# A change to a kernel

A Trainium2 kernel in raw Bass. Each change is traced through the code before it is run; then its result is given, and at the end why.

## The inputs

From the reference program:

~~~python
kernel_name = 'mk_adj_resnorm_d1_adj_r2_3b1262'
_drawn_inputs = setup_inputs
def setup_inputs(seed: int=0):
    np.random.seed(seed)
    _w = jnp.asarray
    def _rec_inputs():
        import jax
        import jax.numpy as jnp
        _gk = jax.random.key(seed)
        x = -0.0002928 + 1 * jax.random.normal(jax.random.fold_in(_gk, 1), (16, 512, 256), jnp.float32)
        _w = (1.0 + jnp.arange(512, dtype=jnp.float32)) ** (-0.5)
        _w = _w / _w.mean()
        _pij = jnp.clip(0.015625 * _w[:, None] * _w[None, :], 0.0, 1.0)
        _a = jax.random.uniform(jax.random.fold_in(_gk, 2), (16, 512, 512)) < _pij
        _a = jnp.logical_or(_a, jnp.swapaxes(_a, -1, -2))
        _a = jnp.logical_or(_a, jnp.eye(512, dtype=bool))
        _af = _a.astype(jnp.float32)
        _af = _af * jax.random.uniform(jax.random.fold_in(_gk, 3), (16, 512, 512), jnp.float32, 0.05, 1)
        adj = _af
        return (x, adj)
    x, adj = _rec_inputs()
    def _L0_gnn_setup():
        import jax, jax.numpy as jnp
        import numpy as np
        B, N, DIN, DOUT, K = (4, 1024, 256, 256, 3)
        key = jax.random.key(seed)
        ks = jax.random.split(key, 8)
        X = jax.random.normal(ks[0], (B, N, DIN), dtype=jnp.float32)
        A = jax.random.uniform(ks[1], (B, N, N), dtype=jnp.float32)
        Wv = jax.random.normal(ks[2], (DIN, DOUT), dtype=jnp.float32) * 0.02
        bv = jax.random.normal(ks[3], (DOUT,), dtype=jnp.float32) * 0.02
        aw = jax.random.normal(ks[4], (2 * DOUT, 1), dtype=jnp.float32) * 0.05
        ab = jax.random.normal(ks[5], (1,), dtype=jnp.float32) * 0.05
        Wk = jax.random.normal(ks[6], (K, DIN, DOUT), dtype=jnp.float32) * 0.02
        bk = jax.random.normal(ks[7], (K, DOUT), dtype=jnp.float32) * 0.02
        return {'X': X, 'A': A, 'Wv': Wv, 'bv': bv, 'aw': aw, 'ab': ab, 'Wk': Wk, 'bk': bk}
    _L0_gnn_all = _L0_gnn_setup()
    _L0_gnn_in = {k: v for k, v in _L0_gnn_all.items() if k in ('Wv', 'bv', 'aw', 'ab', 'Wk', 'bk')}
    del _L0_gnn_all
    return {'x': x, 'adj': adj, 'L0_gnn_Wv': _L0_gnn_in['Wv'], 'L0_gnn_bv': _L0_gnn_in['bv'], 'L0_gnn_aw': _L0_gnn_in['aw'], 'L0_gnn_ab': _L0_gnn_in['ab'], 'L0_gnn_Wk': _L0_gnn_in['Wk'], 'L0_gnn_bk': _L0_gnn_in['bk']}
def setup_inputs(seed=0):
    import zlib
    import numpy as np
    out = dict(_drawn_inputs(seed))
    spreads = {}
    factors = {'L0_gnn_Wv': 4.355, 'L0_gnn_bv': 23.591, 'L0_gnn_aw': 4.428}
    for name, (base, spread) in spreads.items():
        noise = np.random.default_rng([zlib.crc32(name.encode()), seed]).standard_normal(out[name].shape)
        drawn = base * np.exp(spread * noise) if base else spread * noise
        out[name] = jnp.asarray(drawn.astype(out[name].dtype))
    for name, factor in factors.items():
        out[name] = (out[name] * factor).astype(out[name].dtype)
    return out
~~~

## The kernel

This version passes the check below. Parts that the changes do not touch are left out, as marked.

~~~python
from contextlib import ExitStack
import concourse.bass as bass
from concourse import mybir
ALU = mybir.AluOpType
ACT = mybir.ActivationFunctionType
F32 = mybir.dt.float32
F32R = mybir.dt.float32r
P = 128
ROWSUM_EPS = 1e-12
LN_EPS = 1e-5
PAR = 2
WARM_UP = 22
SQUARE = 32
def build(nc, xT, adjT, x, WvT, a_bv, Wk, bk, si_row, out):
    G, N, D = x.shape
    NB = N // P
    KB = D // P
    STEPS = Wk.shape[0]
    assert NB == 4 and KB == 2 and STEPS == 3 and G % 2 == 0 and G >= 8
    HD = D // 2
    PW = HD + 2
    CW = D + PW
    SC = D + HD
    WA = 2 * D
    U1 = D + 2
    PAIR = NB // 2
    HALF = N // 2
# ... lines 28 to 36 stand in the diff
        return g4 - 4 * PAR + n
    with ExitStack() as ctx:
        def sb(name, shape, dt=F32):
# ... lines 40 to 55 left out
        bias_row = sb("bias_row", [P, 2, PW])
        ident = sb("ident", [P, P])
        xT_raw = sb("xT_raw", [P, KB, N])
# ... lines 59 to 64 left out
        x_in = sb("x_in", [P, NB, D])
        c_one = [sb(f"c_one{u}", [P, NB, CW]) for u in range(PAR)]
        c_two = sb("c_two", [P, NB, CW])
        snap = [sb(f"snap{r}", [P, CW]) for r in range(2)]
        u_two = [sb(f"u_two{r}", [P, CW]) for r in range(2)]
        g0s = [sb(f"g0s{u}", [P, NB, 2, PW]) for u in range(PAR)]
        factors = [sb(f"factors{u}", [P, NB, 2]) for u in range(PAR)]
# ... lines 72 to 98 left out
        res_t = sb("res", [P, NB, D])
        t_raw = c_two
        x1_raw = s_raw[:, :, :].rearrange("p (k q) n -> p k (q n)", k=KB)
        h = w_raw[:, :, :, :].rearrange("p k h c -> p (k h c)")[:, 0:NB * D].rearrange("p (b d) -> p b d", b=NB)
        y_last = s_raw
        x_last = xT_raw[:, :, :].rearrange("p k (b d) -> p (k b) d", d=D)
        res_last = adj_in[0][:, 0:2, :].rearrange("p k (b d) -> p (k b) d", d=D)
# ... lines 106 to 111 stand in the diff
            return s_lo[0] if is_last(g4) else v_lo_t
        def y_of(g4):
            return y_last if is_last(g4) else y_t
        def x_in_of(g4):
            return x_last if is_last(g4) else x_in
# ... lines 117 to 130 left out
        xT_loaded = [sem(f"xT_loaded{u}") for u in range(PAR)]
        adj_loaded = [sem(f"adj_loaded{u}") for u in range(PAR)]
        x_loaded = sem("x_loaded")
        stored = sem("stored")
# ... lines 135 to 150 left out
        x_split = sem("x_split")
        s_summed = sem("s_summed")
# ... lines 153 to 172 left out
        g2_ready = sem("g2_ready")
        g0s_ready = sem("g0s_ready")
        z_done = sem("z_done")
        si_turned = sem("si_turned")
        si_row_stored = sem("si_row_stored")
        si_spread = sem("si_spread")
        factors_done = sem("factors_done")
        ones_ready = sem("ones_ready")
        exp_done = sem("exp_done")
# ... lines 182 to 191 left out
        h_done = sem("h_done")
# ... lines 193 to 198 left out
        res_ready = sem("res_ready")
# ... lines 200 to 205 left out
        last_stored = sem("last_stored")
        last_x_loaded = sem("last_x_loaded")
        block = ctx.enter_context(nc.Block())
        LAST = G - 1
        LOOP_FROM, LOOP_TO = 3, G - 5
        PAIR4 = 4 * PAR
        def loads(g4, u):
            return 2 * g4 + 16 - 8 * u
        @block.sync
        def _(sp):
# ... lines 216 to 235 stand in the diff
                if not isinstance(g4, int) or g4 > 4:
                    sp.wait_ge(exp_done, g4)
                sp.dma_start(si_wide[:, :], si_row.to_broadcast([P, N])).then_inc(si_spread, 16)
# ... lines 239 to 243 left out
            sp.dma_start(xT_raw[:, :, HALF:N], xT_of[0, 0][:, :, HALF:N]).then_inc(xT_loaded[0], 16)
            sp.wait_ge(zeroed, 1)
            sp.dma_start(bias_parts[0:STEPS, :, 0:HD], bk.rearrange("s (h n) -> s h n", h=2)).then_inc(rows_loaded, 16)
            load_xT(0, 4, 1, first=True)
            load_adj(0, 0, 0)
            load_adj(0, 4, 1)
# ... lines 250 to 279 stand in the diff
        def _(pool):
            nc.gpsimd.memset(bias_parts[:, :, :], 0.0).then_inc(zeroed, 1)
# ... lines 282 to 315 left out
            def sum_x(g4, u):
# ... lines 317 to 354 left out
            def low_g2(g4, u, half):
                rows = slice(2 * half, 2 * half + 2)
                pool.wait_ge(g2h_ready, fast(g4, 4 - 2 * half))
                nc.gpsimd.tensor_tensor(g2_lo[u][:, rows, :], c_two[:, rows, 0:D], g2_hi[u][:, rows, 0:D].bitcast(F32),
                                        ALU.subtract).then_inc(g2_ready, 2)
# ... lines 360 to 366 left out
            def norm(g4, half):
                rows = slice(2 * half, 2 * half + 2)
                n = done(g4, 2 * half + 2)
                pool.wait_ge(dev_done, n)
                nc.gpsimd.tensor_scalar(var_eps[:, rows], dev_sum[:, rows], 1.0 / D, LN_EPS, ALU.mult, ALU.add)\
                    .then_inc(eps_done, 2)
                if half == 0 and (not isinstance(g4, int) or g4 > 0):
                    pool.wait_ge(res_ready, g4)
                pool.wait_ge(eps_done, n)
                nc.gpsimd.tensor_tensor(rstd[:, rows], var_eps[:, rows], minus_half[:, :], ALU.pow)\
                    .then_inc(rstd_done, 2)
                pool.wait_ge(mean_done, n)
                pool.wait_ge(rstd_done, n)
                nc.gpsimd.tensor_tensor(shift[:, rows], minus_mean[:, rows], rstd[:, rows], ALU.mult)\
                    .then_inc(norm_ready, 2)
            sum_weights()
            low_x(4, 1)
            sum_x(8, 0)
# ... lines 385 to 400 stand in the diff
                low_g2(g4 + 8, u, 1)
# ... lines 402 to 410 stand in the diff
            with pool.Fori(4 * LOOP_FROM, 4 * LOOP_TO, PAIR4) as pair4:
# ... lines 412 to 418 stand in the diff
            mean(LAST4 - 8, 1)
            norm(LAST4 - 8, 0)
            norm(LAST4 - 8, 1)
            for half in range(2):
                mean(LAST4 - 4, half)
                norm(LAST4 - 4, half)
# ... lines 425 to 441 left out
        def _(pe):
            def products_a(g4, u, blocks, k_tiles=range(KB)):
                for b in blocks:
                    if isinstance(g4, int) and g4 == LAST4 and b < 2:
                        pe.wait_ge(c21_done, fast(LAST4, 2 * b - 2))
                        pe.wait_ge(x_split, done(LAST4, 4))
                    elif b >= 2 or g4 >= 4:
                        pe.wait_ge(g2_ready, done(g4, b - 1))
                    rows = slice(b * P, (b + 1) * P)
                    for k in k_tiles:
                        bank = ps_a[:, b % 2, :].rearrange("p (h d) -> p h d", h=2)
                        nc.tensor.matmul(bank, xT_hi[u][:, k, rows], w_hi[:, k, :, 0:D], start=k == 0, stop=False)
                        nc.tensor.matmul(bank, xT_hi[u][:, k, rows], w_lo[:, k, :, 0:D], start=False, stop=False)
                        end = nc.tensor.matmul(bank, xT_lo[u][:, k, rows], w_hi[:, k, :, 0:D], start=False,
                                               stop=k == KB - 1)
                    if KB - 1 in k_tiles:
                        end.then_inc(wa_done, 1)
            def products_b(g4, u, b, start=False):
                if g4 == 0 and b % 2 == 0:
                    pe.wait_ge(x_split, done(g4, b + 2))
                elif b == 0:
                    pe.wait_ge(x_split, done(g4, 4))
                if g4 == LAST4 and b < 2:
                    pe.wait_ge(c12_done, fast(LAST4, 2 * b - 2))
                elif g4 == LAST4:
                    pe.wait_ge(g0s_ready, done(g4, b - 1))
                elif g4 > 0:
                    pe.wait_ge(g0s_ready, done(g4, b - 3))
                rows = slice(b * P, (b + 1) * P)
                bank = (ps_u[:, b, 0:2 * PW] if start else ps_b[:, b % 2, 0:2 * PW]).rearrange("p (h c) -> p h c", h=2)
# ... lines 472 to 481 left out
            def m1(g4, u, r):
                if r == 0:
                    pe.wait_ge(x_split, done(g4, 4))
                if isinstance(g4, int) and g4 == 8:
                    pe.wait_ge(g2_ready, done(4, 3 + r))
                else:
                    pe.wait_ge(c21_done, fast(g4, 2 * r - 2))
                three(ps_a[:, r, 0:CW], quarter(xT_hi[u], 0, 0, r), quarter(xT_lo[u], 0, 0, r), w_hi[:, 0, 0, :],
# ... lines 490 to 495 stand in the diff
                three(ps_b[:, r, 0:CW], quarter(xT_hi[u], 0, 1, r), quarter(xT_lo[u], 0, 1, r), w_hi[:, 1, 0, :],
                      w_lo[:, 1, 0, :], start=True).then_inc(m2_done, 2)
            def m6(g4, u, r):
                if r == 0:
                    pe.wait_ge(s_ready, fast(g4, 4))
                    if isinstance(g4, int) and g4 == 8:
                        pe.wait_ge(t_ready, 4)
                pe.wait_ge(snap1_ready, fast(g4, 2 * r + 2))
                three(ps_a[:, r, 0:CW], combo(s_hi[u], 1, r), combo(s_lo[u], 1, r), t_hi[:, 1, :], t_lo[:, 1, :])\
                    .then_inc(m6_done, 2)
            def m5(g4, u, r):
                pe.wait_ge(c11_done, fast(g4, 2 * r + 2))
                three(ps_b[:, r, 0:CW], combo(s_hi[u], 0, r), combo(s_lo[u], 0, r), t_hi[:, 0, :], t_lo[:, 0, :],
                      start=True).then_inc(m5_done, 2)
            def m7(g4, u, r):
                pe.wait_ge(snap2_ready, fast(g4, 2 * r + 2))
                three(ps_a[:, r, 0:CW], combo(s_hi[u], 2, r), combo(s_lo[u], 2, r), t_hi[:, 2, :], t_lo[:, 2, :])\
                    .then_inc(m7_done, 2)
            def m4(g4, u, r):
                pe.wait_ge(snap3_ready, fast(g4, 2 * r + 2))
                three(ps_a[:, r, 0:CW], quarter(xT_hi[u], 1, 1, r), quarter(xT_lo[u], 1, 1, r), t_hi[:, 3, :],
                      t_lo[:, 3, :]).then_inc(m4_done, 2)
            def m3(g4, u, r):
                pe.wait_ge(c22_done, fast(g4, 2 * r + 2))
                three(ps_b[:, r, 0:CW], combo(s_hi[u], 3, r), combo(s_lo[u], 3, r), w_hi[:, 1, 1, :], w_lo[:, 1, 1, :])\
                    .then_inc(m3_done, 2)
            def spread_first_si():
                pe.wait_ge(g0s_ready, 4)
# ... lines 524 to 527 left out
            def apply_1(g4, u, b, sources=range(NB), bank=None):
# ... lines 529 to 534 left out
                bank = ps_u[:, b, :] if bank is None else bank
                blockwise = isinstance(g4, int) and g4 in (0, 4, LAST4)
# ... lines 537 to 551 left out
            def apply_2(g4, u, b, sources=range(NB)):
                pe.wait_ge(v_ready, done(g4, max(sources) + 1))
                bank = ps_u[:, b, 0:D]
                cols = slice(b * P, (b + 1) * P)
                v_hi, v_lo = v_hi_of(g4), v_lo_of(g4)
                for j in sources:
                    nc.tensor.matmul(bank, al_hi[u][:, j, cols], v_hi[:, j, :], start=j == 0, stop=False)
                    nc.tensor.matmul(bank, al_hi[u][:, j, cols], v_lo[:, j, :], start=False, stop=False)
                    end = nc.tensor.matmul(bank, al_lo[u][:, j, cols], v_hi[:, j, :], start=False,
                                           stop=j == NB - 1)
                if NB - 1 in sources:
                    end.then_inc(t2_done, 1)
            ALL = range(NB)
# ... lines 565 to 612 left out
            for b in ALL:
                apply_1(0, 0, b, sources=ALL[:2])
            for b in ALL:
                apply_1(0, 0, b, sources=ALL[2:])
            def both(m, g4, u):
                m(g4, u, 0)
# ... lines 619 to 630 stand in the diff
            apply_1(4, 1, 0)
            both(m3, 8, 0)
            apply_1(4, 1, 1)
            apply_1(4, 1, 2)
            both(m1, 12, 1)
            apply_1(4, 1, 3)
            def step(g4, u, fast_next=True):
# ... lines 638 to 653 left out
            for g in range(1, LOOP_FROM):
                step(4 * g, g % 2)
            with pe.Fori(4 * LOOP_FROM, 4 * LOOP_TO, PAIR4) as pair4:
                step(pair4, 1)
                step(pair4 + 4, 0)
# ... lines 659 to 675 stand in the diff
                    apply_2(ONE, 0, b, sources)
            free_banks = [ps_b[:, 0, :], ps_b[:, 1, :], ps_a[:, 0, :], ps_a[:, 1, :]]
            pe.wait_ge(g0s_ready, 4 * G)
            for sources in (ALL[:2], ALL[2:]):
                for b in ALL[:2]:
# ... lines 681 to 684 left out
            for b in ALL[:3]:
                pe.wait_ge(h_done, done(ONE, b + 1))
# ... lines 687 to 689 left out
            pe.wait_ge(h_done, done(ONE, 4))
            apply_2(LAST4, 1, 3)
        @block.scalar
        def _(act):
            def split_x(g4, u):
                act.wait_ge(xT_loaded[u], loads(g4, u))
                if g4 > 4:
                    act.wait_ge(m4_done, fast(g4, -4))
                nc.scalar.activation(xT_hi[u][:, :, :], x1_raw if g4 == 4 else xT_raw[:, :, :], ACT.Copy)\
                    .then_inc(xh_ready, 4)
            def split_quarters(g4, u):
                act.wait_ge(xT_loaded[u], loads(g4, u))
                if isinstance(g4, int) and g4 < 16:
                    act.wait_ge(wa_done, g4 - 4)
                else:
                    act.wait_ge(m4_done, fast(g4, -4))
                nc.scalar.activation(xT_hi[u][:, :, 0:HALF], xT_raw[:, :, 0:HALF], ACT.Copy).then_inc(xh_ready, 2)
                nc.scalar.activation(xT_hi[u][:, 1, HALF:N], xT_raw[:, 1, HALF:N], ACT.Copy).then_inc(xh_ready, 2)
            def split_sums(g4, u):
                act.wait_ge(s_summed, fast(g4, 4))
                if not isinstance(g4, int) or g4 >= 16:
                    act.wait_ge(m3_done, fast(g4, -4))
                nc.scalar.activation(s_hi[u][:, :, :], s_raw[:, :, :], ACT.Copy).then_inc(sh_ready, 4)
            def snap_1(g4, r):
                act.wait_ge(m1_done, fast(g4, 2 * r + 2))
                if not isinstance(g4, int) or g4 > 8:
                    act.wait_ge(c22_done, fast(g4, 2 * r - 2))
                nc.scalar.activation(snap[r][:, :], ps_a[:, r, 0:CW], ACT.Copy).then_inc(snap1_ready, 2)
            def snap_2(g4, r):
                act.wait_ge(m6_done, fast(g4, 2 * r + 2))
                if not isinstance(g4, int) or g4 > 8:
                    act.wait_ge(c12_done, fast(g4, 2 * r - 2))
                nc.scalar.activation(u_two[r][:, :], ps_a[:, r, 0:CW], ACT.Copy).then_inc(snap2_ready, 2)
            def snap_3(g4, r):
                act.wait_ge(m7_done, fast(g4, 2 * r + 2))
                act.wait_ge(c11_done, fast(g4, 2 * r + 2))
                nc.scalar.activation(snap[r][:, :], ps_a[:, r, 0:CW], ACT.Copy).then_inc(snap3_ready, 2)
            def leave_c21(g4, u, r):
                act.wait_ge(m4_done, fast(g4, 2 * r + 2))
                nc.scalar.activation(c_one[u][:, 2 + r, :], ps_a[:, r, 0:CW], ACT.Copy).then_inc(c21_done, 2)
            def g2_high(g4, u, half):
                act.wait_ge(c22_done if half else c12_done, fast(g4, 4))
                if half:
                    act.wait_ge(t1_done, done(g4, -4))
                rows = slice(2 * half, 2 * half + 2)
                nc.scalar.activation(g2_hi[u][:, rows, 0:D], c_two[:, rows, 0:D], ACT.Copy).then_inc(g2h_ready, 2)
            def leave_a(g4, u, b):
                act.wait_ge(wa_done, done(wa_base(g4), b + 1))
                if b == 0 and g4 >= 8:
                    act.wait_ge(t1_done, done(g4, -4))
                if b in (0, 2) and g4 >= 8:
                    act.wait_ge(v_done, done(g4, b - 6))
                nc.scalar.activation(g2_hi[u][:, b, 0:D], ps_a[:, b % 2, D:WA], ACT.Copy)
                nc.scalar.activation(c_one[u][:, b, 0:D], ps_a[:, b % 2, 0:D], ACT.Copy).then_inc(g1_ready, 1)
            def factor(g4, u):
# ... lines 745 to 751 stand in the diff
                if b == 0 and first:
                    act.wait_ge(z_done, 1)
                elif b == 0:
# ... lines 755 to 761 stand in the diff
                    act.wait_ge(t2_done, done(g4, -4))
                rows = slice(2 * half, 2 * half + 2)
                nc.scalar.activation(al_hi[u][:, rows, :], alpha[:, rows, :], ACT.Copy).then_inc(alh_ready, 2)
            def v_high(g4, u, half):
                act.wait_ge(v_done, done(g4, 2 * half + 2))
                if half == 0 and (not isinstance(g4, int) or LAST4 > g4 >= 4):
                    act.wait_ge(t2_done, done(g4, 0))
                rows = slice(2 * half, 2 * half + 2)
                nc.scalar.activation(v_hi_of(g4)[:, rows, :], v[:, rows, :], ACT.Copy).then_inc(vh_ready, 2)
            def deviation(g4, b):
                act.wait_ge(mean_done, done(g4, b + 1))
                if b == 0 and (not isinstance(g4, int) or g4 > 0):
                    act.wait_ge(stored, 4 * g4)
# ... lines 775 to 779 left out
            def normalise(g4, half):
                act.wait_ge(norm_ready, done(g4, 2 * half + 2))
# ... lines 782 to 794 stand in the diff
            act.dma_start(a_bv_sb[:, :, :], a_bv).then_inc(a_loaded, 16)
            act.dma_start(wvT[:, :, :], WvT).then_inc(v_loaded, 16)
            act.wait_ge(ident_ready, 1)
            nc.scalar.activation(warm[:, :], ident[:, 0:1], ACT.Exp)
            act.wait_ge(x0_loaded, 16)
            nc.scalar.activation(xT_hi[0][:, :, 0:HALF], xT_raw[:, :, 0:HALF], ACT.Copy).then_inc(xh_ready, 2)
# ... lines 801 to 806 left out
            nc.scalar.activation(xT_hi[0][:, :, HALF:N], xT_raw[:, :, HALF:N], ACT.Copy).then_inc(xh_ready, 2)
# ... lines 808 to 820 left out
            factor(4, 1)
            split_quarters(8, 0)
            split_sums(8, 0)
            act.wait_ge(t_summed, 4)
            nc.scalar.activation(t_hi[:, :, :], t_raw[:, :, :], ACT.Copy).then_inc(th_ready, 4)
# ... lines 826 to 836 stand in the diff
            alpha_high(4, 1, 0)
            alpha_high(4, 1, 1)
# ... lines 839 to 857 stand in the diff
                exponential(g4 + 4, 1 - u, 0)
                exponential(g4 + 4, 1 - u, 1)
                snap_3(g4 + 8, 0)
# ... lines 861 to 913 stand in the diff
            normalise(ONE, 0)
            deviations(ONE, 1)
            act.wait_ge(mean_done, LAST4 + 2)
            for b in range(2):
                nc.scalar.activation(res_last[:, b, :], y_last[:, b, :], ACT.Square, bias=last_minus_mean[:, b:b + 1],
                                     accum_out=dev_sum[:, b:b + 1]).then_inc(dev_done, 1)
            normalise(ONE, 1)
            act.wait_ge(norm_ready, LAST4 + 2)
            for b in range(2):
# ... lines 923 to 947 stand in the diff
                    scores = c_two[:, :, SC:SC + 1]
                nc.vector.transpose(si_turn[:, :].rearrange("p (b r) -> p b r", b=NB),
                                    scores.to_broadcast([P, NB, SQUARE // NB])).then_inc(si_turned, 4)
            def g2_low(g4, u, b):
                dve.wait_ge(g1_ready, done(g4 if g4 < 8 else 8, b + 1))
                if b == 0 and g4 >= 8:
                    dve.wait_ge(g2_ready, g4)
                nc.vector.tensor_tensor(g2_lo[u][:, b, :], ps_a[:, b % 2, D:WA], g2_hi[u][:, b, 0:D].bitcast(F32),
                                        ALU.subtract).then_inc(g2_ready, 1)
            def c11(g4, u, r):
                dve.wait_ge(m2_done, fast(g4, 2 * r + 2))
                dve.wait_ge(snap1_ready, fast(g4, 2 * r + 2))
                nc.vector.tensor_tensor(c_one[u][:, r, :], ps_b[:, r, 0:CW], snap[r][:, :], ALU.add).then_inc(c11_done, 2)
            def c22(g4, u, r):
                dve.wait_ge(m5_done, fast(g4, 2 * r + 2))
                dve.wait_ge(snap3_ready, fast(g4, 2 * r + 2))
                if r == 0 and (not isinstance(g4, int) or g4 > 8):
                    dve.wait_ge(g2_ready, g4)
                    dve.wait_ge(g0s_ready, g4)
                nc.vector.tensor_tensor(c_two[:, 2 + r, :], ps_b[:, r, 0:CW], snap[r][:, :], ALU.add)\
                    .then_inc(c22_done, 2)
            def c12(g4, u, r):
                dve.wait_ge(m3_done, fast(g4, 2 * r + 2))
                dve.wait_ge(snap2_ready, fast(g4, 2 * r + 2))
                nc.vector.tensor_tensor(c_two[:, r, :], ps_b[:, r, 0:CW], u_two[r][:, :], ALU.add).then_inc(c12_done, 2)
            def times_adj(g4, u, half):
                dve.wait_ge(exp_done, done(g4, 2 * half + 2))
                if half == 0:
                    dve.wait_ge(factors_done, done(g4, 4))
                    dve.wait_ge(adj_loaded[u], loads(g4, u))
                for b in (2 * half, 2 * half + 1):
                    nc.vector.scalar_tensor_tensor(alpha[:, b, :], alpha[:, b, :], factors[u][:, b, 0:1],
                                                   adj_in[u][:, b, :], ALU.max, ALU.mult).then_inc(alpha_done, 1)
            def alpha_low(g4, u, half):
                dve.wait_ge(alh_ready, done(g4, 2 * half + 2))
                rows = slice(2 * half, 2 * half + 2)
                nc.vector.tensor_tensor(al_lo[u][:, rows, :], alpha[:, rows, :], al_hi[u][:, rows, :].bitcast(F32),
                                        ALU.subtract).then_inc(al_ready, 2)
            def row_sums(g4, u, half, banks=None):
# ... lines 987 to 989 left out
                nc.vector.scalar_tensor_tensor(denom[:, rows], factors[u][:, rows, 1], ROWSUM_EPS, banks[:, :, D],
                                               ALU.mult, ALU.add).then_inc(denom_done, 2)
# ... lines 992 to 995 left out
            def combine(g4, u, half, banks=None):
                dve.wait_ge(rcp_done, done(g4, 2 * half + 2))
                banks = ps_u[:, 2 * half:2 * half + 2, :] if banks is None else banks
                for b in range(2 * half, 2 * half + 2):
                    nc.vector.scalar_tensor_tensor(v[:, b, :], banks[:, b % 2, 0:D], rcp[u][:, b:b + 1],
                                                   c_one[u][:, b, 0:D], ALU.mult, ALU.add).then_inc(v_done, 1)
# ... lines 1002 to 1005 left out
                                        v_hi_of(g4)[:, rows, :].bitcast(F32), ALU.subtract).then_inc(v_ready, 2)
            def hidden(g4, u, b):
# ... lines 1008 to 1014 stand in the diff
                    if is_last(g4):
                        dve.wait_ge(last_x_loaded, 16)
                    else:
# ... lines 1018 to 1025 stand in the diff
                nodes = slice(half * HALF, (half + 1) * HALF)
                dve.wait_ge(xh_ready, 2 * half + 2)
                nc.vector.tensor_tensor(xT_lo[0][:, :, nodes], xT_raw[:, :, nodes],
                                        xT_hi[0][:, :, nodes].bitcast(F32), ALU.subtract).then_inc(x_split, 2)
# ... lines 1030 to 1041 left out
            for a, scale in enumerate((1.0, -1.0)):
                nc.vector.tensor_scalar(w_raw[:, :, a, SC],
                                        ps_b[:, 1, 0:2 * KB].rearrange("p (k a) -> p k a", a=2)[:, :, a], scale, None,
                                        ALU.mult).then_inc(setup, 1)
            dve.wait_ge(a_loaded, 16)
            dve.wait_ge(zeroed, 1)
            nc.vector.tensor_tensor(a_sum[:, :], a_bv_sb[:, :, 0], a_bv_sb[:, :, 1], ALU.add).then_inc(parts_ready, 1)
            dve.wait_ge(parts_ready, 1)
            nc.vector.tensor_tensor(a_sum[:, :], a_sum[:, :], a_bv_sb[:, :, 2], ALU.mult).then_inc(parts_ready, 1)
            dve.wait_ge(parts_ready, 2)
            nc.vector.scalar_tensor_tensor(bias_parts[:, 0, HD:HD + 1], a_sum[:, 0:1], a_sum[:, 1:2],
                                           a_bv_sb[:, 0, 3:4], ALU.add, ALU.add).then_inc(parts_ready, 1)
# ... lines 1054 to 1079 left out
            g2_low(4, 1, 0)
            row_sums(0, 0, 1)
            invert(0, 0, 1)
            combine(0, 0, 1)
# ... lines 1084 to 1093 stand in the diff
            c11(8, 0, 0)
            c11(8, 0, 1)
            hidden(0, 0, 1)
            alpha_low(4, 1, 1)
# ... lines 1098 to 1111 left out
            def step(g4, u):
# ... lines 1113 to 1118 left out
                v_low(g4, u, 1)
                times_adj(g4 + 4, 1 - u, 0)
                c22(g4 + 8, u, 0)
# ... lines 1122 to 1135 stand in the diff
                invert(g4 + 4, 1 - u, 0)
                combine(g4 + 4, 1 - u, 0)
            for g in range(1, LOOP_FROM):
                step(4 * g, g % 2)
            with dve.Fori(4 * LOOP_FROM, 4 * LOOP_TO, PAIR4) as pair4:
                step(pair4, 1)
                step(pair4 + 4, 0)
            for g in range(LOOP_TO, G - 3):
                step(4 * g, g % 2)
            TWO, ONE = LAST4 - 8, LAST4 - 4
# ... lines 1146 to 1183 stand in the diff
                hidden(ONE, 0, b)
            residual(ONE, 0)
            residual(ONE, 1)
# ... lines 1187 to 1197 left out
            def last_residual(b):
                dve.wait_ge(h_done, done(LAST4, b + 1))
# ... lines 1200 to 1230 left out
def kernel(x, adj, L0_gnn_Wv, L0_gnn_bv, L0_gnn_aw, L0_gnn_ab, L0_gnn_Wk, L0_gnn_bk):
# ... lines 1232 to 1235 left out
    G, N, D = x.shape
    NB, KB = N // P, D // P
# ... lines 1238 to 1251 left out
    si_row = nc.dram_tensor("si_row", [1, N], F32, kind="Internal").ap()
# ... lines 1253 to 1255 left out
~~~

## The check

Each version is built for the chip and then run in the instruction-level simulator with its race detector on. The run must end, and the outputs must be finite and agree with the reference within bounds. A version can fail by a data race, a semaphore race, a deadlock, NaN or inf, wrong values, a read of memory that it has not written, or a refusal by the build. The simulator fills memory that was never written with NaN and refuses most reads of bytes that still belong to an earlier tile.

## Change 1, to the kernel above

~~~diff
--- before.py
+++ after.py
@@ -28,9 +28,9 @@
     QUADS = 4
     xT_of = xT.rearrange("(q u) p k n -> q u p k n", u=PAR)
     adjT_of = adjT.rearrange("(q u) p b n -> q u p b n", u=PAR)
-    x_of = x.rearrange("g (p b) d -> g p (b d)", b=NB)
+    x_of = x.rearrange("(q u) (p b) d -> q u p (b d)", u=PAR, b=NB)
     row_of = si_row.rearrange("o (b q f) -> q (o b) f", b=NB, f=SQUARE)
-    out_of = out.rearrange("g (p b) d -> g p (b d)", b=NB)
+    out_of = out.rearrange("(q u) (p b) d -> q u p (b d)", u=PAR, b=NB)
     def done(g4, n):
         return g4 + n
     def fast(g4, n):
@@ -106,6 +106,8 @@
         LAST4 = 4 * (G - 1)
         def is_last(g4):
             return isinstance(g4, int) and g4 == LAST4
+        def g0_of(g4, u):
+            return c_two[:, :, 0:2 * PW].rearrange("p b (h c) -> p b h c", h=2) if is_last(g4) else g0s[u]
         def v_hi_of(g4):
             return s_hi[0] if is_last(g4) else v_hi_t
         def v_lo_of(g4):
@@ -216,20 +218,20 @@
             def load_xT(q, g4, u, first=False):
                 if not first:
                     sp.wait_ge(x_split, 4 if isinstance(g4, int) and g4 == 8 else g4)
-                    if not isinstance(g4, int) or g4 > 8:
-                        sp.wait_ge(s_summed, fast(g4, 0))
                 sp.dma_start(x1_raw if first else xT_raw[:, :, :], xT_of[q, u]).then_inc(xT_loaded[u], 16)
             def load_adj(q, g4, u):
                 if not isinstance(g4, int) or g4 >= 8:
                     sp.wait_ge(alpha_done, done(g4, -4))
                 sp.dma_start(adj_in[u][:, :, :], adjT_of[q, u]).then_inc(adj_loaded[u], 16)
-            def load_x(g, g4):
+            def load_x(q, g4, u):
                 if not isinstance(g4, int) or g4 > 0:
                     sp.wait_ge(y_done, done(g4, 0))
-                sp.dma_start(x_in[:, :, :].rearrange("p b d -> p (b d)"), x_of[g]).then_inc(x_loaded, 16)
+                sp.dma_start(x_in[:, :, :].rearrange("p b d -> p (b d)"), x_of[q, u]).then_inc(x_loaded, 16)
             def load_w(k, h2, loaded):
                 sp.dma_start(w_raw[:, :, h2, 0:D], Wk[k].rearrange("(k p) n -> p k n", p=P)).then_inc(loaded, 16)
             def spread_si(g4):
+                if is_last(g4):
+                    sp.wait_ge(si_spread, 4 * g4 - 16)
                 sp.wait_ge(si_turned, g4)
                 sp.dma_start(row_of, si_turn[0:P:SQUARE // NB, :]).then_inc(si_row_stored, 16)
                 sp.wait_ge(si_row_stored, 4 * g4)
@@ -250,30 +252,32 @@
             load_xT(1, 8, 0)
             load_adj(1, 8, 0)
             spread_si(4)
-            load_x(0, 0)
+            load_x(0, 0, 0)
             load_xT(1, 12, 1)
-            def step(g, q3, q4, g4, u, xT_next=True):
-                load_adj(q3, g4 + 12, 1 - u)
+            def step(q1, q3, q4, g4, u, xT_next=True):
                 if xT_next:
                     load_xT(q4, g4 + 16, u)
+                load_adj(q3, g4 + 12, 1 - u)
                 spread_si(g4 + 8)
-                load_x(g + 1, g4 + 4)
+                load_x(q1, g4 + 4, 1 - u)
+            def single(g, xT_next=True):
+                step((g + 1) // PAR, (g + 3) // PAR, (g + 4) // PAR, 4 * g, g % PAR, xT_next)
             for g in range(LOOP_FROM):
-                step(g, (g + 3) // 2, (g + 4) // 2, 4 * g, g % 2)
-            with sp.Fori(LOOP_FROM, LOOP_TO, PAR) as g:
-                step(g, (g + 3) // 2, (g + 4) // 2, 4 * g, 1)
-                step(g + 1, (g + 4) // 2, (g + 5) // 2, 4 * g + 4, 0)
+                single(g)
+            with sp.Fori(LOOP_FROM // PAR, LOOP_TO // PAR, 1) as q:
+                step(q + 1, q + 2, q + 2, 8 * q + 4, 1)
+                step(q + 1, q + 2, q + 3, 8 * q + 8, 0)
             for g in range(LOOP_TO, G - 3):
-                step(g, (g + 3) // 2, (g + 4) // 2, 4 * g, g % 2, xT_next=g + 4 < G)
+                single(g, xT_next=g + 4 < G)
             sp.wait_ge(x_split, done(LAST4, 4))
-            sp.dma_start(xT_raw[:, :, :].rearrange("p k n -> p (k n)"), x_of[LAST]).then_inc(last_x_loaded, 16)
+            sp.dma_start(xT_raw[:, :, :].rearrange("p k n -> p (k n)"), x_of[LAST // PAR, 1]).then_inc(last_x_loaded, 16)
             spread_si(LAST4)
-            load_x(G - 2, LAST4 - 4)
+            load_x(LAST // PAR, LAST4 - 4, 0)
             sp.wait_ge(res_ready, LAST4)
-            sp.dma_start(out_of[G - 2], res_t[:, :, :].rearrange("p b d -> p (b d)")).then_inc(last_stored, 16)
+            sp.dma_start(out_of[LAST // PAR, 0], res_t[:, :, :].rearrange("p b d -> p (b d)")).then_inc(last_stored, 16)
             for n in (2, 3):
                 sp.wait_ge(last_block, n - 1)
-                sp.dma_start(out_of[LAST][:, n * D:(n + 1) * D], res_last[:, n, :]).then_inc(last_stored, 16)
+                sp.dma_start(out_of[LAST // PAR, 1][:, n * D:(n + 1) * D], res_last[:, n, :]).then_inc(last_stored, 16)
             sp.wait_ge(stored, 16 * (G - 2))
             sp.wait_ge(last_stored, 64)
         @block.gpsimd
@@ -385,16 +389,18 @@
             low_quarters(8, 0)
             low_weights()
             low_sums(8, 0)
-            def step(g4, u, first=False, std_next=False):
-                if not std_next:
+            def step(g4, u, first=False, block_next=False, sums_ahead=True):
+                if first:
                     sum_x(g4 + 12, 1 - u)
-                if not first:
-                    norm(g4 - 4, 0)
-                if std_next:
+                if block_next:
                     low_x(g4 + 12, 1 - u)
                 else:
                     low_quarters(g4 + 12, 1 - u)
                     low_sums(g4 + 12, 1 - u)
+                if not first:
+                    norm(g4 - 4, 0)
+                if sums_ahead:
+                    sum_x(g4 + 16, u)
                 if not first:
                     norm(g4 - 4, 1)
                 add_bias(g4 + 8, u, 0, 0)
@@ -402,9 +408,9 @@
                 add_bias(g4 + 8, u, 1, 0)
                 add_bias(g4 + 8, u, 1, 1)
                 add_bias(g4 + 8, u, 0, 1)
-                low_g2(g4 + 8, u, 0)
                 mean(g4, 0)
                 mean(g4, 1)
+                low_g2(g4 + 8, u, 0)
             step(0, 0, first=True)
             for g in range(1, LOOP_FROM):
                 step(4 * g, g % 2)
@@ -412,7 +418,7 @@
                 step(pair4, 1)
                 step(pair4 + 4, 0)
             for g in range(LOOP_TO, G - 3):
-                step(4 * g, g % 2, std_next=g == G - 4)
+                step(4 * g, g % 2, block_next=g == G - 4, sums_ahead=g < G - 5)
             norm(LAST4 - 12, 0)
             norm(LAST4 - 12, 1)
             mean(LAST4 - 8, 0)
@@ -490,6 +496,7 @@
                       w_lo[:, 0, 0, :], start=True).then_inc(m1_done, 2)
             def m2(g4, u, r):
                 if isinstance(g4, int) and g4 == 8:
+                    pe.wait_ge(x_split, 12)
                     pe.wait_ge(exp_done, 4)
                 else:
                     pe.wait_ge(c12_done, fast(g4, 2 * r - 2))
@@ -619,12 +626,12 @@
                 m(g4, u, 1)
             products_a(4, 1, ALL[1:])
             apply_2(0, 0, 0)
+            both(m2, 8, 0)
             both(m1, 8, 0)
-            both(m2, 8, 0)
             apply_2(0, 0, 1)
             both(m6, 8, 0)
+            apply_2(0, 0, 2)
             both(m5, 8, 0)
-            apply_2(0, 0, 2)
             both(m7, 8, 0)
             apply_2(0, 0, 3)
             both(m4, 8, 0)
@@ -659,17 +666,17 @@
             for g in range(LOOP_TO, G - 3):
                 step(4 * g, g % 2, fast_next=g < G - 4)
             TWO, ONE = LAST4 - 8, LAST4 - 4
-            products_a(LAST4, 1, ALL[:2])
             products_b(LAST4, 1, 0)
             products_b(LAST4, 1, 1)
-            apply_2(TWO, 1, 0)
-            apply_2(TWO, 1, 1)
+            products_a(LAST4, 1, [0])
             products_b(LAST4, 1, 2)
-            apply_2(TWO, 1, 2)
             products_b(LAST4, 1, 3)
-            apply_2(TWO, 1, 3)
             for b in ALL:
+                apply_2(TWO, 1, b)
+            for b in ALL[:3]:
                 apply_1(ONE, 0, b)
+            products_a(LAST4, 1, [1])
+            apply_1(ONE, 0, 3)
             products_a(LAST4, 1, ALL[2:])
             for sources in (ALL[:2], ALL[2:]):
                 for b in ALL[:3]:
@@ -745,7 +752,7 @@
                 act.wait_ge(g0s_ready, done(g4, 4))
                 if not isinstance(g4, int) or g4 >= 8:
                     act.wait_ge(denom_done, done(g4, -4))
-                nc.scalar.activation(factors[u][:, :, :], g0s[u][:, :, :, HD], ACT.Exp, scale=0.2)\
+                nc.scalar.activation(factors[u][:, :, :], g0_of(g4, u)[:, :, :, HD], ACT.Exp, scale=0.2)\
                     .then_inc(factors_done, 4)
             def exponential(g4, u, b):
                 first = isinstance(g4, int) and g4 == 0
@@ -755,7 +762,7 @@
                     act.wait_ge(si_spread, 4 * g4)
                     act.wait_ge(al_ready, g4)
                 nc.scalar.activation(alpha[:, b, :], ps_b[:, 0, :] if first else si_wide[:, :], ACT.Exp, scale=-0.8,
-                                     bias=g0s[u][:, b, 0, HD:HD + 1]).then_inc(exp_done, 1)
+                                     bias=g0_of(g4, u)[:, b, 0, HD:HD + 1]).then_inc(exp_done, 1)
             def alpha_high(g4, u, half):
                 act.wait_ge(alpha_done, done(g4, 2 * half + 2))
                 if half == 0 and (not isinstance(g4, int) or g4 >= 8):
@@ -782,13 +789,13 @@
                 for b in range(2 * half, 2 * half + 2):
                     nc.scalar.activation(res_t[:, b, :], y_t[:, b, :], ACT.Identity, bias=shift[:, b:b + 1],
                                          scale=rstd[:, b:b + 1]).then_inc(res_ready, 1)
-            def store(g, g4):
+            def store(q, g4, u):
                 act.wait_ge(res_ready, done(g4, 4))
-                act.dma_start(out_of[g], res_t[:, :, :].rearrange("p b d -> p (b d)")).then_inc(stored, 16)
-            def finish(g, g4):
+                act.dma_start(out_of[q, u], res_t[:, :, :].rearrange("p b d -> p (b d)")).then_inc(stored, 16)
+            def finish(q, g4, u):
                 normalise(g4, 0)
                 normalise(g4, 1)
-                store(g, g4)
+                store(q, g4, u)
             def wa_base(g4):
                 return g4 if g4 < 8 else 8
             act.dma_start(xT_raw[:, :, 0:HALF], xT_of[0, 0][:, :, 0:HALF]).then_inc(x0_loaded, 16)
@@ -826,11 +833,11 @@
             v_high(0, 0, 0)
             leave_a(4, 1, 1)
             v_high(0, 0, 1)
+            leave_a(4, 1, 2)
             exponential(4, 1, 0)
             exponential(4, 1, 1)
-            leave_a(4, 1, 2)
+            leave_a(4, 1, 3)
             exponential(4, 1, 2)
-            leave_a(4, 1, 3)
             exponential(4, 1, 3)
             snap_1(8, 0)
             snap_1(8, 1)
@@ -839,19 +846,21 @@
             split_quarters(12, 1)
             snap_2(8, 0)
             snap_2(8, 1)
+            split_sums(12, 1)
             snap_3(8, 0)
             snap_3(8, 1)
             g2_high(8, 0, 1)
             leave_c21(8, 0, 0)
             leave_c21(8, 0, 1)
-            split_sums(12, 1)
             g2_high(8, 0, 0)
+            split_quarters(16, 0)
+            split_sums(16, 0)
+            snap_1(12, 0)
+            snap_1(12, 1)
             factor(8, 0)
             deviations(0, 0)
-            def step(g, g4, u, std_next=False):
-                snap_1(g4 + 8, 0)
+            def step(q, g4, u, snap_next=True, fast_ahead=True, block_ahead=False):
                 v_high(g4, u, 0)
-                snap_1(g4 + 8, 1)
                 snap_2(g4 + 8, 0)
                 v_high(g4, u, 1)
                 snap_2(g4 + 8, 1)
@@ -861,53 +870,56 @@
                 snap_3(g4 + 8, 1)
                 exponential(g4 + 4, 1 - u, 2)
                 exponential(g4 + 4, 1 - u, 3)
-                if std_next:
-                    split_x(g4 + 12, 1 - u)
-                else:
-                    split_sums(g4 + 12, 1 - u)
+                alpha_high(g4 + 4, 1 - u, 0)
                 leave_c21(g4 + 8, u, 0)
                 leave_c21(g4 + 8, u, 1)
-                if not std_next:
-                    split_quarters(g4 + 12, 1 - u)
-                alpha_high(g4 + 4, 1 - u, 0)
-                g2_high(g4 + 8, u, 1)
                 alpha_high(g4 + 4, 1 - u, 1)
                 deviations(g4 - 4, 1)
+                normalise(g4 - 4, 0)
+                g2_high(g4 + 8, u, 1)
+                normalise(g4 - 4, 1)
+                store(q, g4 - 4, 1 - u)
                 g2_high(g4 + 8, u, 0)
-                finish(g - 1, g4 - 4)
+                if fast_ahead:
+                    split_quarters(g4 + 16, u)
+                    split_sums(g4 + 16, u)
+                if block_ahead:
+                    split_x(g4 + 16, u)
+                if snap_next:
+                    snap_1(g4 + 12, 0)
+                    snap_1(g4 + 12, 1)
                 factor(g4 + 8, u)
                 deviations(g4, 0)
             for g in range(1, LOOP_FROM):
-                step(g, 4 * g, g % 2)
-            with act.Fori(LOOP_FROM, LOOP_TO, PAR) as g:
-                step(g, 4 * g, 1)
-                step(g + 1, 4 * g + 4, 0)
+                step((g - 1) // PAR, 4 * g, g % PAR)
+            with act.Fori(LOOP_FROM // PAR, LOOP_TO // PAR, 1) as q:
+                step(q, 8 * q + 4, 1)
+                step(q, 8 * q + 8, 0)
             for g in range(LOOP_TO, G - 3):
-                step(g, 4 * g, g % 2, std_next=g == G - 4)
+                step((g - 1) // PAR, 4 * g, g % PAR, snap_next=g < G - 4, fast_ahead=g < G - 5, block_ahead=g == G - 5)
             TWO, ONE = LAST4 - 8, LAST4 - 4
+            v_high(TWO, 1, 0)
+            v_high(TWO, 1, 1)
             leave_a(LAST4, 1, 0)
-            v_high(TWO, 1, 0)
-            leave_a(LAST4, 1, 1)
-            v_high(TWO, 1, 1)
             for b in range(NB):
                 exponential(ONE, 0, b)
             alpha_high(ONE, 0, 0)
             alpha_high(ONE, 0, 1)
+            factor(LAST4, 1)
             deviations(TWO - 4, 1)
-            finish(G - 4, TWO - 4)
-            factor(LAST4, 1)
+            finish(LAST // PAR - 1, TWO - 4, 0)
+            for b in range(NB):
+                exponential(LAST4, 1, b)
+            leave_a(LAST4, 1, 1)
             deviations(TWO, 0)
             v_high(ONE, 0, 0)
             leave_a(LAST4, 1, 2)
             v_high(ONE, 0, 1)
-            exponential(LAST4, 1, 0)
             leave_a(LAST4, 1, 3)
-            for b in range(1, NB):
-                exponential(LAST4, 1, b)
             alpha_high(LAST4, 1, 0)
             alpha_high(LAST4, 1, 1)
             deviations(TWO, 1)
-            finish(G - 3, TWO)
+            finish(LAST // PAR - 1, TWO, 1)
             v_high(LAST4, 1, 0)
             deviations(ONE, 0)
             v_high(LAST4, 1, 1)
@@ -923,25 +935,24 @@
                 nc.scalar.activation(res_last[:, b, :], y_last[:, b, :], ACT.Identity, bias=last_shift[:, b:b + 1],
                                      scale=last_rstd[:, b:b + 1]).then_inc(res_ready, 1)
             act.wait_ge(res_ready, LAST4 + 2)
-            act.dma_start(out_of[LAST][:, 0:2 * D], res_last[:, 0:2, :].rearrange("p b d -> p (b d)"))\
+            act.dma_start(out_of[LAST // PAR, 1][:, 0:2 * D], res_last[:, 0:2, :].rearrange("p b d -> p (b d)"))\
                 .then_inc(last_stored, 16)
         @block.vector
         def _(dve):
             def leave_b(g4, u, b, start=False):
                 dve.wait_ge(wb_done, done(g4 if start else 8, b + 1))
-                if not start:
-                    dve.wait_ge(h_done, done(g4, b - 7))
-                    if b == 0:
-                        dve.wait_ge(g0s_ready, g4)
+                if not start and b == 0:
+                    dve.wait_ge(g2_ready, g4)
+                    dve.wait_ge(g0s_ready, g4)
                 bank = ps_u[:, b, 0:2 * PW] if start else ps_b[:, b % 2, 0:2 * PW]
-                nc.vector.tensor_tensor(g0s[u][:, b, :, :], bank.rearrange("p (h c) -> p h c", h=2), bias_row[:, :, :],
+                nc.vector.tensor_tensor(g0_of(g4, u)[:, b, :, :], bank.rearrange("p (h c) -> p h c", h=2), bias_row[:, :, :],
                                         ALU.add).then_inc(g0s_ready, 1)
             def turn_si(g4, u, blockwise=False):
                 if not isinstance(g4, int) or g4 >= 8:
                     dve.wait_ge(si_row_stored, 4 * g4 - 16)
                 if blockwise:
                     dve.wait_ge(g0s_ready, done(g4, 4))
-                    scores = g0s[u][:, :, 1, HD:HD + 1]
+                    scores = g0_of(g4, u)[:, :, 1, HD:HD + 1]
                 else:
                     dve.wait_ge(c22_done, fast(g4, 4))
                     dve.wait_ge(c12_done, fast(g4, 4))
@@ -1008,7 +1019,7 @@
                 dve.wait_ge(t2_done, done(g4, b + 1))
                 nc.vector.scalar_tensor_tensor(h[:, b, :].rearrange("p (h d) -> p h d", h=2),
                                                ps_u[:, b, 0:D].rearrange("p (h d) -> p h d", h=2), rcp[u][:, b:b + 1],
-                                               g0s[u][:, b, :, 0:HD], ALU.mult, ALU.add).then_inc(h_done, 1)
+                                               g0_of(g4, u)[:, b, :, 0:HD], ALU.mult, ALU.add).then_inc(h_done, 1)
             def residual(g4, b):
                 dve.wait_ge(h_done, done(g4, b + 1))
                 if b == 0:
@@ -1018,8 +1029,8 @@
                         dve.wait_ge(x_loaded, 4 * g4 + 16)
                     if not isinstance(g4, int) or g4 > 0:
                         dve.wait_ge(mean_done, g4)
-                        if not is_last(g4):
-                            dve.wait_ge(res_ready, g4)
+                if not is_last(g4) and (not isinstance(g4, int) or g4 > 0):
+                    dve.wait_ge(res_ready, done(g4, b - 3))
                 nc.vector.scalar_tensor_tensor(y_of(g4)[:, b, :], h[:, b, :], 0.0, x_in_of(g4)[:, b, :], ALU.max,
                                                ALU.add, accum_out=y_sum[:, b:b + 1]).then_inc(y_done, 1)
             def first_split(half):
@@ -1084,10 +1095,10 @@
             g2_low(4, 1, 1)
             v_low(0, 0, 0)
             v_low(0, 0, 1)
+            g2_low(4, 1, 2)
             times_adj(4, 1, 0)
-            g2_low(4, 1, 2)
+            g2_low(4, 1, 3)
             times_adj(4, 1, 1)
-            g2_low(4, 1, 3)
             dve.wait_ge(t_summed, 4)
             hidden(0, 0, 0)
             alpha_low(4, 1, 0)
@@ -1122,14 +1133,13 @@
                 c22(g4 + 8, u, 1)
                 hidden(g4, u, 0)
                 times_adj(g4 + 4, 1 - u, 1)
+                alpha_low(g4 + 4, 1 - u, 0)
                 c12(g4 + 8, u, 0)
                 c12(g4 + 8, u, 1)
                 turn_si(g4 + 8, u)
-                hidden(g4, u, 1)
-                alpha_low(g4 + 4, 1 - u, 0)
-                hidden(g4, u, 2)
                 alpha_low(g4 + 4, 1 - u, 1)
-                hidden(g4, u, 3)
+                for b in range(1, NB):
+                    hidden(g4, u, b)
                 for b in range(NB):
                     residual(g4, b)
                 row_sums(g4 + 4, 1 - u, 0)
@@ -1146,38 +1156,37 @@
             row_sums(TWO, 1, 1)
             invert(TWO, 1, 1)
             combine(TWO, 1, 1)
-            g2_low(LAST4, 1, 0)
+            leave_b(LAST4, 1, 0)
+            leave_b(LAST4, 1, 1)
             v_low(TWO, 1, 0)
             v_low(TWO, 1, 1)
-            g2_low(LAST4, 1, 1)
+            leave_b(LAST4, 1, 2)
+            leave_b(LAST4, 1, 3)
+            turn_si(LAST4, 1, blockwise=True)
+            g2_low(LAST4, 1, 0)
             times_adj(ONE, 0, 0)
             times_adj(ONE, 0, 1)
             hidden(TWO, 1, 0)
-            leave_b(LAST4, 1, 0)
             alpha_low(ONE, 0, 0)
             hidden(TWO, 1, 1)
-            leave_b(LAST4, 1, 1)
             alpha_low(ONE, 0, 1)
-            hidden(TWO, 1, 2)
-            leave_b(LAST4, 1, 2)
-            residual(TWO, 0)
-            hidden(TWO, 1, 3)
-            leave_b(LAST4, 1, 3)
-            turn_si(LAST4, 1, blockwise=True)
-            for b in range(1, NB):
+            for b in range(2, NB):
+                hidden(TWO, 1, b)
+            for b in range(NB):
                 residual(TWO, b)
+            times_adj(LAST4, 1, 0)
             row_sums(ONE, 0, 0)
             invert(ONE, 0, 0)
             combine(ONE, 0, 0)
+            g2_low(LAST4, 1, 1)
             row_sums(ONE, 0, 1)
             invert(ONE, 0, 1)
             combine(ONE, 0, 1)
             v_low(ONE, 0, 0)
             v_low(ONE, 0, 1)
             g2_low(LAST4, 1, 2)
-            times_adj(LAST4, 1, 0)
+            times_adj(LAST4, 1, 1)
             g2_low(LAST4, 1, 3)
-            times_adj(LAST4, 1, 1)
             alpha_low(LAST4, 1, 0)
             alpha_low(LAST4, 1, 1)
             for b in range(3):
~~~

### Trace

1. Hunks in order.
   - `x_of`/`out_of` are split into (q, u). New `g0_of` puts the last graph's G0 in `c_two` columns 0:260.
   - SP: `load_xT` loses its `s_summed` wait, the order of xT and adj loads swaps, the last `spread_si` gains a `si_spread` wait, and the loop becomes q = 1..4.
   - Pool: `sum_x(g4 + 16)` runs ahead; `low_g2` half 0 moves behind `mean`.
   - PE: `m2(8)` goes before `m1(8)` with `x_split` 12; tail products are reordered.
   - ACT: `snap_1`, `split_quarters` and `split_sums` move one step ahead; `normalise` is interleaved; the tail is reordered.
   - DVE: `leave_b` waits change, `residual` waits per block, `alpha_low` is earlier, and `leave_b`/`turn_si` of the last graph are earlier.

2. Indices, with G = 16, LAST = 15, LAST4 = 60. SP loop q=1 gives `step(2, 3, 3, 12, 1)`: for g=3, (g+1)//2=2, (g+3)//2=3, (g+4)//2=3. Its second call has g=4: 2, 3, 4, as written. At q=4 the calls are g=9 and g=10. `load_x` takes 1-u, the parity of g+1. ACT q=1 stores graph 2 as (1,0), then graph 3 as (1,1). The tail stores (6,0)=12, (6,1)=13, (7,0)=14, (7,1)=15. Every graph is stored once.

3. Can `load_xT` overwrite `xT_raw` while `sum_x` reads it? The remaining wait is `x_split` >= g4, met by `low_quarters` of the previous graph. On Pool, `sum_x(12)` precedes `low_quarters(12)` in step 0, and later `sum_x(g4 + 16)` lies a step before its `low_quarters`. The Trainium skill's GPSIMD reference says each Q7 core begins the next instruction after its own share, and completion needs all eight cores. Completion of `low_quarters` therefore implies that every core has left `sum_x`. The ACT reader `split_quarters` feeds `xh_ready`; the wait in `low_quarters` is left out.

4. Does the look-ahead block? Pool step 0: `sum_x(12)`, `low_quarters(12)` (x_split 16), `low_sums(12)`, `sum_x(16)`. SP step 0 first issues `load_xT(2,16,0)` on x_split 16, making `xT_loaded[0]` 48 = `loads(16,0)`. ACT `split_quarters(16)` waits `m4_done` 4 and `split_sums(16)` waits `m3_done` 4, both from graph 8, queued on PE with inputs from earlier ACT and DVE work. In step g4, `sum_x(g4+16)` stands after `norm(g4-4,0)`, whose `dev_done` comes from ACT `deviations(g4-4, ...)`, ahead of ACT's `split_sums(g4+16)`. No circle.

5. `s_raw` holds one graph. `sum_x(16)` follows `low_sums(12)` on Pool, and ACT copies graph 12 in `split_sums(12)` earlier. The waits inside `sum_x` and `low_sums` are left out. The final sum is g=10, for 56; `block_ahead` at g=11 makes `split_x(60)`, and `low_x(60)` runs at g=12. Its `m4_done` wait is 48, graph 52 complete, the last user of `xT_hi[1]`.

6. `snap_1(g4+12)` writes `snap[r]`, read by `c22(g4+8)`. Its wait `fast(g4+12, 2r-2)` is g4+2r+2, and c22 of graph g4+8 ends row r at exactly that value. It also waits for `m1(g4+12)`: the prologue's `m1(12)` stands behind `apply_1(4,1,2)`, needing `c21_done` 2 and 4 and `x_split` 16. ACT's `leave_c21(8,0)` comes earlier. PE's step lines are partly left out; `fast_next` matches `snap_next` at g < 12.

7. Does `m2(8)` before `m1(8)` lose a wait? The m1 wait on `g2_ready` 7 and 8 protects `ps_a`. m2 writes `ps_b`: `exp_done` 4 covers the first score row in bank 0, and `x_split` 12 covers the xT parts. Graph 4's G0 used `ps_u`, since `products_b` for it waits `g0s_ready` b+1. The bank 1 setup reads come long before on DVE.

8. Middle DVE step: `alpha_low(g4+4, 0)` now precedes c12. It needs `alpha_high`, after ACT's `snap_3(g4+8,1)`, which needs m7 and c11, not c12. `times_adj` half 1 precedes it. No cycle appears in the printed part.

9. `low_g2(g4+8, 0)` now waits behind `mean(g4)`, hence residual(g4). That residual waits `res_ready` g4+b-3, exactly block b of graph g4-4. ACT normalises it with Pool `norm(g4-4)` earlier in the same step. The next `c22` comes after residual on DVE, so its `g2_ready` wait can be met. The `y_t` overwrite is ordered block by block. `mean` overwriting `minus_mean` follows `norm(g4-4,1)`, which waited all `dev_done`.

10. Si row: between successive spreads, `load_adj` waits `alpha_done` g4+8, which implies exponentials, which imply the previous `si_spread`. The last spread has no such load before it, and `sp.wait_ge(si_spread, 4 * g4 - 16)` fills that place (224 = 14 spreads, graphs 1..14). `si_turn` is held by `si_row_stored` 224.

11. `c_two` as last G0: width 2*130=260 fits in CW=386. Readers of graph 56 are `low_g2` and `g2_high` (`g2_ready` 60), `add_bias` (`g0s_ready` 60) and `turn_si` on DVE, in column 384, outside the region. `leave_b` block 0 waits both counts. `factor`, `exponential`, `turn_si` and `hidden` all read through `g0_of`. Lines 1187 to 1197 and 1200 to 1230 are left out.

12. Tail circle test. PE: b0, b1, a0, b2 (g0s_ready 61), b3 (62), apply_2(52), apply_1(56, 0..2), a1, apply_1(56, 3), a2, a3. DVE: `leave_b` 0, 1, `v_low(52)`, `leave_b` 2, 3, `turn_si`, `g2_low` 0, `times_adj(56)`. ACT: `v_high(52)`, `leave_a` 0 (v_done 54, already combined), exponentials(56), `alpha_high`, factor(60), finish(48), exponentials(60). These need `al_ready` 60 from `alpha_low(56,1)`, standing before DVE's residual(52), and the spread, which needs `exp_done` 60. Residual(52,3) needs `res_ready` 52 from finish(48), ahead of exponentials(60). `leave_a` 1 needs a1, behind `apply_1(56, 0..2)` and `hidden(52)`. `g2_low` 1 gives 62, which a3 needs. `row_sums(56,0,1)` needs apply_1(56,3), queued before a2. All advance.

13. `times_adj(60,1,0)` overwrites alpha only after the exponentials, which follow `al_ready` 60 and `alpha_high(56)`. Adj 60 was loaded at SP step 12.

14. Forecast: no fault in the printed lines. The riskiest new access is `leave_b` writing the last G0 into `c_two`, closed by `dve.wait_ge(g2_ready, g4)` with the `g0s_ready` wait. The remaining doubt lies in unseen waits and in the dropped `s_summed` wait.

Verdict before the run: it passes the check (chance of passing: 77 in 100).

### Result

The version passed the check.

## Why change 1 passed

A near version failed with a data race:

~~~text
RaceCondition: Single-core race (core 0)
WRITE(si_row) without proper synchronization with prior op READ(si_row) that updates si_spread to 224, but this WRITE only waited on si_spread >= 208. Both are SDMA packets (numbered per (queue, engine) ring, over the whole run, in the order their producers registered them): prior is packets on HWDGE queue of SP (qSPDynamicHW) engines 0,1,2,3,4,5,6,7,8,9,10,11,12,13,14,15 (#77 on engine 0); current is packets on HWDGE queue of SP (qSPDynamicHW) engines 0,1,2,3 (#80 on engine 0): the two DMAs spray these bytes over their engines differently (or the simulator does not know which engine moves whi [cut]
[cut]
~~~

From that version to this one:

~~~diff
--- before.py
+++ after.py
@@ -231,4 +231,6 @@
                 sp.dma_start(w_raw[:, :, h2, 0:D], Wk[k].rearrange("(k p) n -> p k n", p=P)).then_inc(loaded, 16)
             def spread_si(g4):
+                if is_last(g4):
+                    sp.wait_ge(si_spread, 4 * g4 - 16)
                 sp.wait_ge(si_turned, g4)
                 sp.dma_start(row_of, si_turn[0:P:SQUARE // NB, :]).then_inc(si_row_stored, 16)
~~~

The tightest place is the DRAM row `si_row`. `spread_si` writes it by DMA and then reads it by DMA into `si_wide`, raising `si_spread` by 16. The next call's write must wait until that read has completed, since the message shows the two DMAs on different sets of engines.

In the repeated steps `load_adj` stands before `spread_si`. Its `alpha_done` wait implies the exponentials of an earlier graph, and each opening exponential waited on `si_spread`. Between the 14th spread and the last `spread_si(LAST4)` there is no `load_adj`. The waits there are `y_done` in `load_x`, then `x_split` before the DMA into `xT_raw`, then `si_turned`. None of these implies that the 14th spread has completed.

The line that keeps it right is `sp.wait_ge(si_spread, 4 * g4 - 16)`. With g4 = 60 it waits for 224, which is 14 spreads of 16, graphs 1 to 14.

The near version lacks exactly this line. Its message says the write to `si_row` "only waited on si_spread >= 208" while the prior read "updates si_spread to 224": 13 spreads known, 14 needed.

The rule comes from the message and from the DMA page: two DMAs on one queue are not ordered across the engines over which their packets are spread, and only the full semaphore count shows that the first has finished.

On a chip. No chip run of this version is shown, and a pass in the simulator leaves that open.

The trace in hindsight. The forecast was right. Step 10 decided it, naming the missing `load_adj` and the count 224. Step 14 ranks `leave_b` into `c_two` as the riskiest access, while the near version broke at `si_row`. The numbers of step 11 stand: SC = D + HD = 256 + 128 = 384 lies outside columns 0:260, and CW is 386. So does the `al_ready` 60 of step 12, since done(56, 4) = 60. Steps 3, 5, 8 and 11 rest partly on left-out lines; the pass settles for the simulator the doubt about the dropped `s_summed` wait.

To carry over. When waits are moved or queue entries reordered around a DRAM scratch row reused by successive DMAs, check for the first and last use as well as the loop that the write is ordered, directly or through other waits, after the full completion count of the previous read, unless both DMAs move the same bytes on the same rings.
